# A change to a kernel

A Trainium2 kernel in raw Bass. Each change is traced through the code before it is run; then its result is given, and at the end why.

## The inputs

From the reference program:

~~~python
kernel_name = 'mk_pixart_resid_d1_seqx_r4_2f8f26'
~~~

The reference program's inputs, by name, type and shape:

~~~text
x: float32 [2, 1024, 256]
ctx_1024: float32 [2, 154, 256]
condB_tau: float32 [2]
fside_BxS2_0: float32 [2, 154]
L0_xcond_Wq: float32 [256, 256]
L0_xcond_bq: float32 [256]
L0_xcond_Wk: float32 [256, 256]
L0_xcond_bk: float32 [256]
L0_xcond_Wv: float32 [256, 256]
L0_xcond_bv: float32 [256]
L0_xcond_Wo: float32 [256, 256]
L0_xcond_bo: float32 [256]
L0_ffn_router_w: float32 [256, 8]
L0_ffn_router_b: float32 [8]
L0_ffn_w1: float32 [8, 256, 2048]
L0_ffn_b1: float32 [8, 2048]
L0_ffn_w2: float32 [8, 1024, 256]
L0_ffn_b2: float32 [8, 256]
~~~

## The kernel

This version passes the check below. Parts that the changes do not touch are left out, as marked.

~~~python
from contextlib import ExitStack
import numpy as np
import concourse.bass as bass
from concourse import mybir
ALU = mybir.AluOpType
ACT = mybir.ActivationFunctionType
AX_X = mybir.AxisListType.X
F32 = mybir.dt.float32
BF16 = mybir.dt.bfloat16
I32 = mybir.dt.int32
U32 = mybir.dt.uint32
P = 128
BATCH, SEQ, DIM = 2, 1024, 256
HEADS, HDIM = 16, 16
# ... lines 15 to 18 left out
EXPERTS, HIDDEN = 8, 1024
EPS = 1e-5
SCALE = HDIM ** -0.5
TOKENS = BATCH * SEQ
TILES = TOKENS // P
CHUNK = 512
CHUNKS = TOKENS // CHUNK
CHUNKS_LAST = CHUNKS - 1
TPC = CHUNK // P
KD = DIM // P
GROUPS = HEADS // 4
# ... lines 30 to 45 left out
HALF_BANKS = -(-(HEADS // KD) // HEADS_PER_BANK)
SCORE_BANKS = KD * HALF_BANKS
UNITS_PER_GROUP = 5
UNITS = GROUPS * UNITS_PER_GROUP
EXPERT_W = KD * 2 * HQ + KH * DIM
UP_W = KD * 2 * HQ
# ... lines 52 to 59 stand in the diff
RANK_CONSTANTS_AT = (0, 10)
Q_AT = {1: (-1, 2), 2: (-1, 11), 3: (0, 9)}
TURN_X, PROJECT_0, PROJECT_1, LESS_HIGH_0, LESS_HIGH_1, LESS_MID_0, LESS_MID_1 = 0, 2, 4, 5, 6, 8, 9
HALF = HEADS // KD
PAIRS = len(Q_PARTS)
PROBS = 6
WARM_UPS = 20
# ... lines 67 to 70 left out
def items_of(groups):
    items, tile = [], 0
    for n, full in enumerate(groups):
# ... lines 74 to 84 left out
    return item[1] if item[0] == "full" else FULL_TILES + item[1]
ARRIVALS = list(dict.fromkeys(tile_of(item) for item in FIRST_ITEMS))
def position_of(task, items):
    return items.index(("mixed", task))
def fulls_upto(j, items):
    return sum(item[0] == "full" for item in items[:j + 1])
ROUND_AT = 1.5 * 2.0 ** 30
ROUND_PIECES_AT = ROUND_AT * PIECE / P
MAX_TILES = TOKENS // P
ARGMAX_AT = {0: (CHUNKS_LAST, 2), 1: (CHUNKS_LAST, 6)}
RANK_AT = {0: (CHUNKS_LAST, 3), 1: (CHUNKS_LAST, 7)}
PLACE_AT = {0: (CHUNKS_LAST, 4), 1: (CHUNKS_LAST, 8)}
def constants():
    p = np.arange(P)
    parts = {
        "ident": np.eye(P),
        "rest_rows": ((p[:, None] // 32 == np.arange(4)[None, :]) & (p[:, None] % 32 < REST)) * 1.0,
        "upper": (p[:, None] < p[None, :]) * 1.0,
        "minus_lane": np.tile(-p, (P, 1)),
        "first_expert": np.tile(EXPERTS - np.arange(EXPERTS), (P, 1)),
        "room_rounded": np.tile(ROUND_AT + P * p, (P, 1)),
        "token_number": P * np.arange(TILES)[None, :] + p[:, None] + 1,
# ... lines 107 to 123 left out
    at, spans = 0, {}
# ... lines 125 to 130 left out
def build(nc, x, ctx_t, tau, delta, wq, bq, wk, bk, wv, bv, wo, bo, rw, rb, weights, b1, b2, const, ones, minus_ones, out,
# ... lines 132 to 134 left out
    with ctx:
# ... lines 136 to 139 left out
        def sem(name):
            return ctx.enter_context(nc.semaphore(name))
# ... lines 142 to 145 left out
        def const_of(name):
            return consts[:, SPANS[name][0]:SPANS[name][1]]
        ident = const_of("ident")
# ... lines 149 to 164 left out
        v_rest = sb("v_rest", [P, BATCH, GROUPS, 4, 32], stack=early)
        x_sb = sb("x_sb", [P, TILES, DIM], stack=early)
        row_buf = sb("row_buf", [P, TPC, 2 * DIM], stack=early)
        bo_sb = sb("bo_sb", [P, DIM], stack=early)
        wo_sb = sb("wo_sb", [P, KD, DIM], stack=early)
        rw_sb = sb("rw_sb", [P, KD, EXPERTS], stack=early)
        rb_sb = sb("rb_sb", [P, EXPERTS], stack=early)
# ... lines 172 to 185 left out
        logits = sb("logits", [P, TILES, EXPERTS], stack=early)
# ... lines 187 to 204 left out
        attn_t = sb("attn_t", [P, 2, GROUPS, CHUNK], stack=early)
        inverse = sb("inverse", [P, TPC, HEADS], stack=early)
        attn = sb("attn", [P, TPC, DIM], stack=early)
        attn_nt = sb("attn_nt", [P, TPC, KD, P], stack=early)
        x2n_t = sb("x2n_t", [P, TPC, KD, P], stack=early)
# ... lines 210 to 212 left out
        before = sb("before", [P, CHUNKS, EXPERTS], BF16, early)
# ... lines 214 to 217 left out
        slot_lane = sb("slot_lane", [P, TILES], stack=early)
        room_hot = sb("room_hot", [P, TILES, P], stack=early)
        token_at = sb("token_at", [P, TILES, P], stack=early)
# ... lines 221 to 263 left out
        score_ps, st_ps, o_ps, work_ps = banks[0:2], banks[2:4], banks[4:6], banks[6:8]
# ... lines 265 to 269 left out
        s_x = [sem(f"s_x{c}") for c in range(CHUNKS)]
# ... lines 271 to 285 left out
        q_loaded = [sem(f"q_loaded{c}") for c in range(CHUNKS)]
# ... lines 287 to 311 left out
        x_biased = sem("x_biased")
        o_copied = sem("o_copied")
        on_ready = sem("on_ready")
# ... lines 315 to 340 left out
        x2_done = sem("x2_done")
        ln2_stats = sem("ln2_stats")
        ln2_done = sem("ln2_done")
        x2t_ready = sem("x2t_ready")
        x2t_copied = sem("x2t_copied")
        logits_ready = sem("logits_ready")
        logits_done = sem("logits_done")
        onehot_done = sem("onehot_done")
        before_done = sem("before_done")
        rank_ready = sem("rank_ready")
        rank_read = sem("rank_read")
# ... lines 352 to 357 stand in the diff
        rooms_done = sem("rooms_done")
        info_ready = sem("info_ready")
        routed = sem("routed")
        pieces_placed = sem("pieces_placed")
        pieces_ready = sem("pieces_ready")
        mixed_routed = sem("mixed_routed")
# ... lines 364 to 379 left out
        y_added = sem("y_added")
        block = ctx.enter_context(nc.Block())
        def stack_slot(c):
            return (c + 2) % 3
        def route_due(c, i, table):
            return [chunk for chunk, at in table.items() if (c, i) == at]
# ... lines 386 to 391 stand in the diff
                engine.wait_ge(sem_of, n - back + 1)
        def piece_due(q, j, ahead):
            n = j + ahead
            items = (FIRST_ITEMS if n < ITEMS else LATER_ITEMS) if q == 0 else LATER_ITEMS
            item = items[n % ITEMS]
            return [item[1]] if item[0] == "mixed" and n < ITEMS else []
        def w_piece_free(engine, q, task):
# ... lines 399 to 401 left out
            elif not isinstance(q, int) or q > 0:
                engine.wait_ge(y_ready, ITEMS * q - ITEMS + position_of(MIXED_TILES - 1, LATER_ITEMS) + 1)
        def piece_number(task, at):
            return FULL_TILES + PIECES * task + at
        def weights_of(expert, first, last):
            return w_sb[:, bass.ds(expert, 1), first:last].rearrange("p o n -> p (o n)")
        table_size = QUARTERS * EXPERTS * 2 * HIDDEN_BLOCKS * P
        b1_table = q_parts.rearrange("c d w s -> (c d w s)")[0:table_size].rearrange(
# ... lines 410 to 424 stand in the diff
            return [chunk for chunk, at in table.items() if (c, i) == at]
        def q_ps(c):
            return o_ps if c == 2 else work_ps
        def max_due(c, i):
            return [(c - at[0], m) for m, at in enumerate(MAX_AT) if i == at[1] and 0 <= c - at[0] < CHUNKS]
        def stack_at(h):
            return KD * (h % HALF) + h // HALF
        def score_step(i):
            bank_of, t = divmod(i, TPC)
            m, n = divmod(bank_of, HALF_BANKS)
# ... lines 435 to 439 left out
        def _(sp):
            def load_x(c):
                sp.dma_start(x_sb[:, TPC * c:TPC * (c + 1), :],
# ... lines 443 to 453 left out
            def load_first_q(m):
                for n, part in enumerate(Q_PARTS):
# ... lines 456 to 462 left out
            def load_q(c):
                if c >= 3:
                    sp.wait_ge(st_ready, UNITS * (c - 2))
                for n, part in enumerate(Q_PARTS):
# ... lines 467 to 473 left out
            def load_k(b):
                sp.wait_ge(k_split_done, b + 1)
                for n, part in enumerate(K_PARTS):
# ... lines 477 to 480 left out
            def store_rows(t):
                sp.wait_ge(ln2_done, t + 1)
                sp.dma_start(rows[P * t:P * (t + 1), :], row_buf[:, t % TPC, :]).then_inc(rows_stored[t % TPC], 16)
# ... lines 484 to 502 left out
            sp.dma_start(wo_sb[:, :, :], wo.rearrange("(k p) n -> p k n", p=P)).then_inc(s_out_weights, 16)
            sp.dma_start(rw_sb[:, :, :], rw.rearrange("(k p) n -> p k n", p=P)).then_inc(s_out_weights, 16)
            sp.dma_start(rb_sb[:, :], rb.rearrange("(o n) -> o n", o=1).to_broadcast([P, EXPERTS])).then_inc(s_out_weights, 16)
# ... lines 506 to 510 left out
            sp.dma_start(rows[TOKENS:TOKENS + P, :], row_buf[:, 0, :]).then_inc(zeros_stored, 16)
            for c in range(-1, CHUNKS):
# ... lines 513 to 517 left out
                if c == CHUNKS - 1:
                    sp.wait_ge(st_ready, UNITS * c)
                    sp.wait_ge(max_loaded[1], 16 * CHUNKS)
# ... lines 521 to 524 left out
            sp.wait_ge(st_ready, UNITS * CHUNKS)
            load_experts(0, EXPERTS - 1, EXPERTS)
            sp.wait_ge(pv_done, UNITS * CHUNKS)
# ... lines 528 to 545 left out
        def _(pool):
            pool.memset(row_buf[:, 0, :], 0.0).then_inc(pool_ready, 1)
# ... lines 548 to 551 left out
            def power(var, rstd, mv, t0, n, signal):
                number = n if signal is rstd2_done else 1
                pool.tensor_scalar(var[:, t0:t0 + n], mv[:, t0:t0 + n, 1], EPS, None, ALU.add).then_inc(pool_step, 1)
# ... lines 555 to 564 left out
            def add_bo(t):
# ... lines 566 to 568 left out
                pool.tensor_tensor(x_sb[:, t, :], x_sb[:, t, :], bo_sb[:, :], ALU.add).then_inc(x_biased, 1)
# ... lines 570 to 575 left out
            def token_of(t):
                pool.wait_ge(placed, t // TPC + 1)
                pool.tensor_scalar(token_at[:, t, :], const_of("minus_lane"), slot_lane[:, t:t + 1],
                                   const_of("token_number")[:, t:t + 1], ALU.is_equal, ALU.mult).then_inc(tokens_at, 1)
# ... lines 580 to 592 left out
            mask = const_of("rest_rows")
            wide = mask.rearrange("p (o j q) -> p o j q", o=1, q=1).to_broadcast([P, GROUPS, 4, HDIM])
            for b in range(BATCH):
                pool.wait_ge(v_copied, b + 1)
                pool.tensor_tensor(v_main[:, b, :, 0:HDIM], v_tmp[:, b, 0, :].rearrange("p (h d) -> p h d", d=HDIM),
                                   bv_sb[:, :].rearrange("p (h d) -> p h d", d=HDIM), ALU.add).then_inc(v_done, 1)
                pool.tensor_tensor(v_tmp[:, b, 1, :], v_tmp[:, b, 1, :], bv_sb[:, :], ALU.add).then_inc(v_biased, 1)
                pool.wait_ge(v_biased, b + 1)
                pool.tensor_tensor(v_rest[:, b, :, :, 0:HDIM],
                                   v_tmp[:, b, 1, :].rearrange("p (g j d) -> p g j d", g=GROUPS, j=4), wide,
                                   ALU.mult).then_inc(v_done, 1)
                pool.tensor_copy(v_rest[:, b, :, :, HDIM],
                                 mask.rearrange("p (o j) -> p o j", o=1).to_broadcast([P, GROUPS, 4])).then_inc(v_done, 1)
# ... lines 606 to 619 left out
            for c, i in SCHEDULE:
                for t in due(c, i, RESIDUAL):
                    power2(t)
                for chunk in ln_due(c, i, STATS1_AT):
# ... lines 624 to 626 left out
                    load_ones(1, ones_loaded)
                    load_ones(2, ones_loaded)
                if c == BO_AT[0] and 0 <= i - BO_AT[1] < TILES:
                    add_bo(i - BO_AT[1])
                for n in range(TPC):
                    for chunk in route_due(c, i - n, PLACE_AT):
# ... lines 633 to 639 stand in the diff
            for n in range(TPC):
                pool.wait_ge(rows_stored[n], 16 * CHUNKS)
            def gather(j):
                if j == FULL_TILES:
                    pool.wait_ge(mixed_routed, 1)
                pool.indirect_dma_start(slot_io[:, j, :], None, rows,
# ... lines 646 to 659 left out
            def start_y(j):
                pool.wait_ge(gathered[j], 16)
                y = slot_io[:, j, DIM:2 * DIM]
                if j >= FULL_TILES:
                    pool.wait_ge(b2_loaded[j - FULL_TILES], 16)
                    pool.tensor_tensor(y, y, b2_lane[:, j - FULL_TILES, :], ALU.add).then_inc(y_started, 1)
                else:
                    expert = pool.value_load(tile_expert[0:1, j:j + 1], min_val=0, max_val=EXPERTS - 1)
                    pool.tensor_tensor(y, y, b2_sb[:, bass.ds(expert, 1), :].rearrange("p o n -> p (o n)"),
                                       ALU.add).then_inc(y_started, 1)
# ... lines 670 to 673 left out
            for n, j in enumerate(ARRIVALS):
# ... lines 675 to 694 left out
        def _(pe):
# ... lines 696 to 699 left out
            keep_busy(WARM_UPS, st_ps[0])
# ... lines 701 to 729 left out
            def scores(c, i):
                n = STEPS * c + i
# ... lines 732 to 735 left out
                    pe.wait_ge(ones_loaded, 32)
                if i == 0 and c in (0, 2):
                    pe.wait_ge(k_loaded[c // 2], 16 * (PAIRS + 1))
                if c == 0 and i % (TPC * HALF_BANKS) == 0:
                    pe.wait_ge(first_q_loaded[i // (TPC * HALF_BANKS)], 16 * PAIRS)
                if c > 0 and i == 0:
# ... lines 742 to 750 stand in the diff
                    at = KD * (first + n) + m
                    ins = pe.matmul(score_bank(c, i)[:, CTX * n:CTX * (n + 1)],
                                    q_stack[0:STACK, stack_slot(c), at, P * t:P * (t + 1)],
                                    k_stack[0:STACK, c // 2, at, 0:CTX], start=True, stop=True)
                ins.then_inc(score_ready, 1)
            def turn_max(c, m):
# ... lines 757 to 761 left out
                pe.wait_ge(q_low, KD * (CHUNKS - 1 if c >= 1 else 1))
# ... lines 763 to 767 left out
                turned = work_ps[1][0:3 * HALF, 0:CHUNK // 2].bitcast(BF16)
# ... lines 769 to 772 left out
            def scores_t(c, u):
                n = UNITS * c + u
# ... lines 775 to 777 left out
                if u % (UNITS // KD) == 0:
                    pe.wait_ge(max_loaded[u // (UNITS // KD)], 16 * (c + 1))
                if n >= 2:
                    pe.wait_ge(probs_ready, n - 1)
                g, j = u // UNITS_PER_GROUP, u % UNITS_PER_GROUP - 1
                if j < 0:
                    for j in range(4):
                        ins = pe.matmul(st_ps[n % 2][32 * j:32 * j + 32, :],
                                        k_stack[0:STACK_T, c // 2, stack_at(4 * g + j), HEAD_ROWS:CTX_PAD],
                                        q_stack[0:STACK_T, stack_slot(c), stack_at(4 * g + j), :], start=True, stop=True)
                else:
                    ins = pe.matmul(st_ps[n % 2][:, :], k_stack[0:STACK_T, c // 2, stack_at(4 * g + j), 0:HEAD_ROWS],
                                    q_stack[0:STACK_T, stack_slot(c), stack_at(4 * g + j), :], start=True, stop=True)
                ins.then_inc(st_ready, 1)
            def values_rest(c, g):
                group = GROUPS * c + g
                pe.wait_ge(probs_ready, UNITS_PER_GROUP * group + 1)
                if group == 0:
                    pe.wait_ge(q_low, KD * 2)
                if group >= 2:
                    pe.wait_ge(o_copied, group - 1)
                pe.matmul(o_ps[group % 2][:, :], v_rest[:, c // 2, g, :, :].rearrange("p j n -> p (j n)"),
                          probs[:, UNITS_PER_GROUP * group % PROBS, :], start=True, stop=False,
                          skip_group_check=True).then_inc(pv_done, 1)
            def values(c, g):
                group = GROUPS * c + g
                n = UNITS_PER_GROUP * group + 1
                pe.wait_ge(probs_ready, n + 4)
                for j in range(4):
                    pe.matmul(o_ps[group % 2][32 * j:32 * j + 32, :], v_main[:, c // 2, 4 * g + j, :],
                              probs[:, (n + j) % PROBS, :], start=False, stop=True,
                              skip_group_check=True).then_inc(pv_done, 1)
            def rank(c, ps):
                pe.wait_ge(onehot_done, c + 1)
                pe.wait_ge(before_done, c + 1)
                if c == 0:
                    pe.wait_ge(max_done, STEPS * CHUNKS)
# ... lines 815 to 821 left out
                if c == CHUNKS - 1:
# ... lines 823 to 827 left out
                          start=True, stop=False)
                for t in range(TPC - 1):
                    pe.matmul(ranks[:, EXPERTS * (t + 1):].rearrange("p (t e) -> p t e", e=EXPERTS), ones_b[:, :],
                              all_tiles(onehot_b[:, TPC * c + t, :], TPC - 1 - t), start=False, stop=False)
                pe.matmul(ranks.rearrange("p (t e) -> p t e", e=EXPERTS), ones_b[:, :], all_tiles(before[:, c, :], TPC),
                          start=False, stop=True).then_inc(rank_ready, 1)
# ... lines 834 to 850 stand in the diff
                    pe.wait_ge(probs_ready, UNITS * CHUNKS)
                pe.wait_ge(q_low, KD * (CHUNKS - 1))
                for g in range(GROUPS):
                    ins = pe.transpose(out_ps(t)[0][:, P * g:P * (g + 1)],
                                       attn_t[:, c % 2, g, P * (t % TPC):P * (t % TPC + 1)], ident)
                ins.then_inc(o_turned, 1)
            def turn_on(t):
                pe.wait_ge(on_ready, t + 1)
                if t == TILES - 1:
                    pe.wait_ge(rank_read, CHUNKS - 1)
                if t > 0 and t % TPC == 0:
                    pe.wait_ge(x2t_copied, t)
                elif t % TPC >= 2 and t < TILES - TPC:
                    pe.wait_ge(x2t_copied, t - 1)
                pe.wait_ge(mt_copied, min(KD * (t // TPC + 2), KD * CHUNKS))
                for k in range(KD):
                    ins = pe.transpose(out_ps(t)[1][:, P * k:P * (k + 1)], attn[:, t % TPC, P * k:P * (k + 1)], ident)
# ... lines 868 to 879 stand in the diff
                pe.wait_ge(ln2_done, t + 1)
                if t % TPC == TPC - 1:
                    pe.wait_ge(mt_copied, min(KD * (t // TPC + 2) + 1, KD * CHUNKS))
                if t % TPC < TPC - 1 and t < TILES - TPC:
                    pe.wait_ge(on_copied, t + 2)
                if t == TILES - 1:
                    pe.wait_ge(first_copied, 1)
                for k in range(KD):
                    ins = pe.transpose(out_ps(t)[1][:, P * k:P * (k + 1)], row_buf[:, t % TPC, P * k:P * (k + 1)], ident)
# ... lines 889 to 903 stand in the diff
                for m in range(KD):
                    for k in range(KD):
                        ins = pe.matmul(ps[m][:, 0:CTX_PAD], wk_by_digit[:, k, P * m:P * (m + 1)], ctx_sb[:, k, b, :],
                                        start=(k == 0), stop=(k == KD - 1))
                    ins.then_inc(k_ready, 1)
            pe.wait_ge(s_ident, 16)
            turn_x(0)
            pe.wait_ge(wk_ready, KD)
            project_k(0, score_ps)
# ... lines 913 to 916 left out
            for b in range(BATCH):
                for k in range(KD):
                    ins = pe.matmul(st_ps[b][:, 0:DIM], ctx_sb[:, k, b, 0:HEAD_ROWS], wv_sb[:, k, :],
                                    start=(k == 0), stop=(k == KD - 1))
                for j in range(4):
                    for k in range(KD):
                        ins = pe.matmul(st_ps[b][32 * j:32 * j + 32, DIM:2 * DIM], ctx_sb[:, k, b, HEAD_ROWS:CTX_PAD],
# ... lines 924 to 926 left out
            for c, i in SCHEDULE:
                for at, do in ((TURN_X, turn_x), (PROJECT_0, lambda chunk: project_q(chunk, 0)),
                               (PROJECT_1, lambda chunk: project_q(chunk, 1)),
                               (LESS_HIGH_0, lambda chunk: less(chunk, 0, 0)), (LESS_HIGH_1, lambda chunk: less(chunk, 1, 0)),
                               (LESS_MID_0, lambda chunk: less(chunk, 0, 1)), (LESS_MID_1, lambda chunk: less(chunk, 1, 1))):
                    for chunk in q_due(c, i, at):
                        do(chunk)
                if c + 1 < CHUNKS:
# ... lines 935 to 943 stand in the diff
                    rank(chunk, score_ps[0])
                for chunk, m in max_due(c, i):
                    turn_max(chunk, m)
                for at, step in ((ROUTE, route), (TURN_O, turn_o), (PROJECT, project_out), (TURN_X2, turn_x2),
                                 (TURN_ON, turn_on)):
                    for t in due(c, i, at):
# ... lines 950 to 952 left out
            rank(CHUNKS - 2, out_ps(TILES - 1)[1])
# ... lines 954 to 959 left out
            collect(0, FIRST_COLLECTED, out_ps(TILES - 1)[1], True, True).then_inc(first_ready, 1)
# ... lines 961 to 964 left out
            rank(CHUNKS - 1, score_ps[0])
            pe.wait_ge(s_b1, 16)
            pe.transpose(o_ps[1][:, 0:P], b1_sb[:, :, :].rearrange("p a m -> p (a m)"), ident).then_inc(b1_turned, 1)
            collect(FIRST_COLLECTED, TILES - TPC, work_ps[1], True, False)
            keep_busy(BUSY_BEFORE_REST, o_ps[0])
            collect(TILES - TPC, TILES, work_ps[1], False, True).then_inc(rest_ready, 1)
            keep_busy(BUSY_BEFORE_ROOMS, o_ps[0])
            pe.wait_ge(rooms_done, 2)
            pe.matmul(st_ps[0][:, 0:FULL_TILES], room_tokens[:, :], room_to_slot[:, :], start=True,
# ... lines 974 to 1085 left out
        def _(act):
# ... lines 1087 to 1109 left out
            def load_first_high(m, pairs):
                act.wait_ge(q_high, m + 1)
                for n, part in enumerate(Q_PARTS):
# ... lines 1113 to 1115 left out
            def copy_max(c, m):
# ... lines 1117 to 1119 left out
                act.activation(max_t[0:3 * HALF, m, :], work_ps[1][0:3 * HALF, 0:CHUNK // 2].bitcast(BF16),
# ... lines 1121 to 1125 left out
            def exps(c, u):
                n = UNITS * c + u
# ... lines 1128 to 1130 left out
                act.activation(probs[:, n % PROBS, :], st_ps[n % 2][:, :], ACT.Exp, scale=SCALE).then_inc(probs_ready, 1)
            def copy_o(c, g):
                group = GROUPS * c + g
                act.wait_ge(pv_done, UNITS_PER_GROUP * (group + 1))
                if c >= 2:
                    act.wait_ge(o_turned, TPC * (c - 1))
                act.activation(attn_t[:, c % 2, g, :], o_ps[group % 2][:, :], ACT.Copy).then_inc(o_copied, 1)
            def copy_on(t):
# ... lines 1139 to 1141 left out
                act.activation(attn_nt[:, t % TPC, :, :].rearrange("p k n -> p (k n)"), out_ps(t)[1][:, 0:DIM],
                               ACT.Copy).then_inc(on_copied, 1)
            def copy_x2(t):
# ... lines 1145 to 1147 left out
                act.activation(x2n_t[:, t % TPC, :, :].rearrange("p k n -> p (k n)"), out_ps(t)[1][:, 0:DIM],
# ... lines 1149 to 1165 left out
            for b in range(BATCH):
                act.wait_ge(v_ready, b + 1)
                act.activation(v_tmp[:, b, :, :].rearrange("p w n -> p (w n)"), st_ps[b][:, :],
                               ACT.Copy).then_inc(v_copied, 1)
            for c, i in SCHEDULE:
                for t in due(c, i, COPY_ON):
                    copy_on(t)
                for t in due(c, i, COPY_X2):
# ... lines 1174 to 1176 left out
                    load_max(chunk, m)
                for at, do in ((TURN_X, copy_xt), (PROJECT_0, lambda chunk: q_highs(chunk, 0)),
                               (PROJECT_1, lambda chunk: q_highs(chunk, 1)),
                               (LESS_HIGH_0, lambda chunk: q_mids(chunk, 0)), (LESS_HIGH_1, lambda chunk: q_mids(chunk, 1)),
                               (LESS_MID_0, lambda chunk: q_lows(chunk, 0)), (LESS_MID_1, lambda chunk: q_lows(chunk, 1))):
                    for chunk in q_due(c, i, at):
# ... lines 1183 to 1189 stand in the diff
            for t in range(TILES - TPC, TILES):
                copy_on(t)
            act.wait_ge(first_ready, 1)
            act.activation(first_tokens[:, :], out_ps(TILES - 1)[1][:, 0:P], ACT.Copy).then_inc(first_copied, 1)
            for t in range(TILES - TPC, TILES):
                copy_x2(t)
# ... lines 1196 to 1259 left out
        def _(dve):
# ... lines 1261 to 1275 left out
            def stats1_of(c):
                dve.wait_ge(s_x[c], 16)
                for t in range(TPC * c, TPC * (c + 1)):
                    step(dve.bn_stats(stats1[:, t, :], x_sb[:, t, :]))
# ... lines 1280 to 1283 left out
            def norm1(c):
# ... lines 1285 to 1287 left out
                for t in range(TPC):
                    n = TPC * c + t
                    ins = dve.tensor_scalar(xn[:, c % 2, t, :], x_sb[:, n, :], mv1[:, n, 0:1], rstd1[:, n:n + 1],
                                            ALU.subtract, ALU.mult)
                ins.then_inc(ln1_done, 1)
            def rest_of_first_q(m):
                dve.wait_ge(q_high, m + 1)
                dve.scalar_tensor_tensor(q_rest[:, m, :], work_ps[m][:, :], bq_sb[:, m:m + 1], q_split[:, 0, m, 0, :],
                                         ALU.add, ALU.subtract).then_inc(q_rest_done, 1)
# ... lines 1297 to 1301 left out
            def scale_k(b, ps):
                for m in range(KD):
                    dve.wait_ge(k_ready, KD * b + m + 1)
                    ins = dve.tensor_scalar(k_full[:, b, m, :], ps[m][:, 0:CTX_PAD], bk_sb[:, m:m + 1], tau_sb[:, b:b + 1],
                                            ALU.add, ALU.mult)
# ... lines 1307 to 1320 left out
            scale_k(0, score_ps)
# ... lines 1322 to 1330 left out
            dve.tensor_scalar(minus_ident_b[:, :], ident, -1.0, None, ALU.mult).then_inc(minus_ready, 1)
            norm1(2)
            dve.tensor_copy(ident_b, ident).then_inc(ident_ready, 1)
            def rank_constants():
                dve.wait_ge(s_consts, 16)
                step(dve.tensor_copy(upper_b[:, :], const_of("upper")))
                step(dve.memset(ones_b[:, :], 1.0))
                dve.tensor_scalar(before[:, 0, :], const_of("room_start"), 1.0 / P, None, ALU.mult).then_inc(before_done, 1)
            def maxes(c, i):
                n = STEPS * c + i
# ... lines 1341 to 1345 left out
            def split_max(c, m):
                dve.wait_ge(max_done, STEPS * c + STEPS // KD * (m + 1))
# ... lines 1348 to 1351 left out
            def normalise(t):
                dve.wait_ge(o_turned, t + 1)
                o = out_ps(t)[0][:, :].rearrange("p (h n) -> p h n", n=32)
# ... lines 1355 to 1358 left out
                dve.tensor_tensor(attn[:, t % TPC, :].rearrange("p (h d) -> p h d", d=HDIM), o[:, :, 0:HDIM],
                                  inverse[:, t % TPC, :].rearrange("p (h o) -> p h o", o=1).to_broadcast([P, HEADS, HDIM]),
                                  ALU.mult).then_inc(on_ready, 1)
            def residual(t):
                dve.wait_ge(proj_ready, t + 1)
                if t == 0:
                    dve.wait_ge(zeros_stored, 16)
                dve.wait_ge(x_biased, t + 1)
# ... lines 1367 to 1373 stand in the diff
                step(dve.bn_stats(stats2[:, t, :], row_buf[:, t % TPC, DIM:2 * DIM]))
                settle()
                dve.bn_aggr(mv2[:, t, :], stats2[:, t, :]).then_inc(ln2_stats, 1)
            def norm2(t):
                dve.wait_ge(rstd2_done, t + 1)
                dve.tensor_scalar(row_buf[:, t % TPC, 0:DIM], row_buf[:, t % TPC, DIM:2 * DIM], mv2[:, t, 0:1],
                                  rstd2[:, t:t + 1], ALU.subtract, ALU.mult).then_inc(ln2_done, 1)
            def logits_of(t):
# ... lines 1382 to 1388 stand in the diff
                return ap.rearrange("p (o e) -> p o e", o=1).to_broadcast([P, TPC, EXPERTS])
            def argmax(c):
                at = slice(TPC * c, TPC * (c + 1))
                dve.wait_ge(logits_done, TPC * (c + 1))
                step(dve.tensor_reduce(best[:, at], logits[:, at, :], AX_X, ALU.max))
                settle()
                step(dve.tensor_tensor(key[:, :, :], logits[:, at, :], wide_e(best[:, at]), ALU.is_equal))
                settle()
                step(dve.tensor_tensor(key[:, :, :], key[:, :, :], row_e(const_of("first_expert")), ALU.mult))
# ... lines 1398 to 1400 left out
                dve.tensor_tensor(onehot_b[:, at, :], row_e(const_of("first_expert")), wide_e(best[:, at]),
                                  ALU.is_equal).then_inc(onehot_done, 1)
            def count_before(c):
                dve.wait_ge(onehot_done, c)
                step(dve.tensor_reduce(chunk_count[:, :], onehot_b[:, TPC * (c - 1):TPC * c, :].rearrange("p t e -> p e t"),
                                       AX_X, ALU.add))
# ... lines 1407 to 1409 left out
                dve.tensor_tensor(before[:, c, :], before[:, c - 1, :], chunk_count[:, :], ALU.add).then_inc(before_done, 1)
            def place_of(c, ps):
                at = slice(TPC * c, TPC * (c + 1))
                dve.wait_ge(rank_ready, c + 1)
                dve.tensor_tensor(place[:, :, :], ps[:, 0:TPC * EXPERTS].rearrange("p (t e) -> p t e", e=EXPERTS),
                                  onehot_b[:, at, :], ALU.mult).then_inc(rank_read, 1)
                dve.wait_ge(rank_read, c + 1)
                step(dve.tensor_reduce(slot[:, at], place[:, :, :], AX_X, ALU.add))
                settle()
                step(dve.tensor_scalar(room[:, at], slot[:, at], -(P - 1) / 2, ROUND_AT, ALU.add, ALU.add))
                settle()
                dve.scalar_tensor_tensor(slot_lane[:, at], room[:, at], ROUND_AT, slot[:, at], ALU.subtract,
                                         ALU.subtract).then_inc(placed, 1)
            def hots_of(c):
                for t in range(TPC * c, TPC * (c + 1)):
                    dve.tensor_scalar(room_hot[:, t, :], const_of("room_rounded"), room[:, t:t + 1], None,
                                      ALU.is_equal).then_inc(rooms_hot, 1)
            for c, i in SCHEDULE:
                for at, do in ((LOGITS, logits_of), (NORMALISE, normalise), (RESIDUAL, residual), (NORM2, norm2)):
                    for t in due(c, i, at):
                        do(t)
                if c + 1 < CHUNKS:
                    maxes(c + 1, i)
                    if (i + 1) % (STEPS // KD) == 0:
                        split_max(c + 1, i // (STEPS // KD))
                for t in due(c, i, RESIDUAL):
                    stats2_of(t)
                for chunk in route_due(c, i, ARGMAX_AT):
                    argmax(chunk)
                    count_before(chunk + 1)
                for chunk in route_due(c, i, PLACE_AT):
                    place_of(chunk, score_ps[0])
                    hots_of(chunk)
                for chunk in ln_due(c, i, STATS1_AT):
# ... lines 1444 to 1448 left out
            argmax(CHUNKS - 2)
            count_before(CHUNKS - 1)
            for t in range(TILES - TPC, TILES):
                normalise(t)
            place_of(CHUNKS - 2, out_ps(TILES - 1)[1])
# ... lines 1454 to 1458 left out
            hots_of(CHUNKS - 2)
            for t in range(TILES - TPC // 2, TILES):
                norm2(t)
            for t in range(TILES - TPC, TILES):
                logits_of(t)
# ... lines 1464 to 1469 stand in the diff
            step(dve.scalar_tensor_tensor(minus_left[:, :], rounded[:, :], ROUND_AT, totals, ALU.subtract, ALU.subtract))
            step(dve.scalar_tensor_tensor(full_rows[:, :], rounded[:, :], ROUND_AT, const_of("room_start"),
                                          ALU.subtract, ALU.subtract))
            settle()
            step(dve.scalar_tensor_tensor(left_key[:, :], minus_left[:, :], float(EXPERTS), const_of("first_expert"),
                                          ALU.mult, ALU.add))
            step(dve.tensor_reduce(all_full[:, :], full_rows[:, :], AX_X, ALU.add))
# ... lines 1477 to 1481 left out
            step(dve.tensor_scalar(may_follow[:, :], all_full[:, :], -1.0 / P, float(FULL_TILES), ALU.mult, ALU.add))
            settle()
            step(dve.tensor_reduce(left_rank[:, :], longer[:, :, :], AX_X, ALU.add))
# ... lines 1485 to 1489 left out
            step(dve.scalar_tensor_tensor(spans[:, 0:2, :], twice(own_tile[:, :]), float(P), twice(full_rows[:, :]),
                                          ALU.mult, ALU.add))
            settle()
            masks = const_of("of_expert").rearrange("p (w e) -> p w e", e=EXPERTS)
            step(dve.tensor_tensor(span_of[:, 0:2, :], spans[:, 0:2, :], masks[:, 0:2, :], ALU.mult))
            settle()
            step(dve.tensor_reduce(room_span[:, 0:2], span_of[:, 0:2, :], AX_X, ALU.add))
            settle()
            step(dve.tensor_tensor(room_used[:, :], room_span[:, 1:2], const_of("within_room"), ALU.is_gt))
            settle()
            dve.tensor_scalar(room_to_slot[:, :], const_of("slot_less_within"), room_span[:, 0:1], room_used[:, 0:1],
                              ALU.is_equal, ALU.mult).then_inc(rooms_done, 1)
            dve.wait_ge(rest_ready, 1)
            dve.wait_ge(first_copied, 1)
            dve.tensor_tensor(room_tokens[:, :], work_ps[1][:, 0:P], first_tokens[:, :], ALU.add).then_inc(rooms_done, 1)
# ... lines 1505 to 1509 left out
            step(dve.tensor_tensor_scan(last_slot[:, :], const_of("one8"), spans[:, 0, :], 0.0, ALU.mult, ALU.add))
            settle()
            ended_of(ended[:, :, :], const_of("slot_start")[0:1, :], last_slot[0:1, :])
            def rows_of(token_of, first, last):
# ... lines 1514 to 1516 left out
                step(dve.scalar_tensor_tensor(spare[:, :, first:last], both(token_of), 0.0,
                                              const_of("spare_row").rearrange("p (w j) -> p w j", w=2)[:, :, first:last],
                                              ALU.is_equal, ALU.mult))
                settle()
                return dve.scalar_tensor_tensor(slot_row[:, :, first:last], both(token_of), -1.0, spare[:, :, first:last],
                                                ALU.add, ALU.add)
            dve.wait_ge(info_ready, 1)
            rows_of(st_ps[0][:, 0:FULL_TILES], 0, FULL_TILES).then_inc(routed, 1)
            step(dve.tensor_reduce(expert_f[:, :], ended[:, :, :], AX_X, ALU.add))
# ... lines 1526 to 1528 left out
            step(dve.tensor_scalar(left_rounded[:, :], minus_left[:, :], -(PIECE - 1) / 2, -ROUND_PIECES_AT, ALU.add, ALU.add))
            step(dve.tensor_scalar(minus_split[:, :], own_tile[:, :], 0.0, -1.0, ALU.is_equal, ALU.mult))
            step(dve.scalar_tensor_tensor(spans[:, 3, :], own_tile[:, :], float(TOKENS), full_rows[:, :], ALU.mult, ALU.add))
            settle()
            step(dve.scalar_tensor_tensor(spans[:, 2, :], left_rounded[:, :], ROUND_PIECES_AT, minus_split[:, :],
                                          ALU.add, ALU.mult))
            settle()
            step(dve.tensor_tensor(span_of[:, 2:4, :], spans[:, 2:4, :], masks[:, 2:4, :], ALU.mult))
            settle()
            step(dve.tensor_reduce(room_span[:, 2:4], span_of[:, 2:4, :], AX_X, ALU.add))
            settle()
            step(dve.tensor_tensor(room_left[:, :], room_span[:, 3:4], const_of("within_room"), ALU.is_equal))
            settle()
            dve.tensor_scalar(room_to_piece[:, :, :, :].rearrange("p a b u -> p (a b u)"), const_of("piece_less_part"),
                              room_span[:, 2:3], room_left[:, 0:1], ALU.is_equal, ALU.mult).then_inc(pieces_placed, 1)
            step(dve.tensor_tensor_scan(last_piece[:, :], const_of("one8"), spans[:, 2, :], 0.0, ALU.mult, ALU.add))
            settle()
            ended_of(pieces_ended[:, :, :], const_of("piece_start")[0:1, :], last_piece[0:1, :])
            ended_of(lanes_ended[:, :, :], const_of("lane_piece"), last_piece[:, :])
            settle()
            step(dve.tensor_reduce(piece_f[:, :], pieces_ended[:, :, :], AX_X, ALU.add))
            step(dve.tensor_reduce(lane_f[:, :], lanes_ended[:, :, :], AX_X, ALU.add))
# ... lines 1551 to 1555 left out
            step(dve.tensor_tensor(lane_row[:, :, 0:QUARTERS],
                                   lane_f[:, :].rearrange("p (u o) -> p u o", o=1).to_broadcast([P, MIXED_TILES, QUARTERS]),
                                   const_of("bias_row").rearrange("p (o k) -> p o k", o=1).to_broadcast([P, MIXED_TILES, QUARTERS]),
                                   ALU.add))
# ... lines 1560 to 1566 left out
            def bias(q, j, items, first):
# ... lines 1568 to 1571 left out
                if kind == "full":
                    b1_now = b1_sb[:, bass.ds(first + experts[number], 1), :].rearrange("p o (m n) -> p (o m) n", n=1)
                    dve.tensor_tensor(hidden[:, ring(j), :, :], h_ps[ring(j)][:, :].rearrange("p (m n) -> p m n", n=P),
                                      b1_now.to_broadcast([P, HIDDEN_BLOCKS, P]), ALU.add).then_inc(biased, 1)
                else:
                    dve.wait_ge(b1_loaded, 16 * MIXED_TILES * q + 16 * number + 16)
                    dve.tensor_tensor(hidden[:, ring(j), :, :].rearrange("p m n -> p (m n)"), h_ps[ring(j)][:, :],
                                      b1_lane[:, :], ALU.add).then_inc(biased, 1)
            def gated(n, j, items):
                kind, number = items[j]
                dve.wait_ge(gate_ready, n + 1)
                if kind == "full":
                    slot_used(y_ready, dve, n, j)
                    dve.tensor_tensor(act_ut[:, ring(j), :, :], hidden[:, ring(j), 0:KH, :], gate[:, ring(j), :, :],
                                      ALU.mult).then_inc(u_ready, 1)
                else:
                    dve.tensor_tensor(act_u[:, :, :], hidden[:, ring(j), 0:KH, :], gate[:, ring(j), :, :],
                                      ALU.mult).then_inc(u_mixed, 1)
# ... lines 1590 to 1599 left out
            def add_y(n, j, items):
# ... lines 1601 to 1605 left out
                dve.tensor_tensor(y, y_ps[ring(j)][:, 0:DIM], y, ALU.add).then_inc(y_added, 1)
# ... lines 1607 to 1641 left out
def kernel(**inputs):
# ... lines 1643 to 1674 left out
    args.append(nc.dram_tensor("q_parts", (CHUNKS, DIM, 3, CHUNK), BF16).ap())
# ... lines 1676 to 1681 left out
~~~

## The check

Each version is built for the chip and then run in the instruction-level simulator with its race detector on. The run must end, and the outputs must be finite and agree with the reference within bounds. A version can fail by a data race, a semaphore race, a deadlock, NaN or inf, wrong values, a read of memory that it has not written, or a refusal by the build. The simulator fills memory that was never written with NaN and refuses most reads of bytes that still belong to an earlier tile. The race detector takes semaphore waits and drains, with what follows from them, as order. Queue order serves between TensorE's matmuls and transposes, except in the row-tile case below; on another engine it does not order a compute instruction's write after an earlier compute instruction's read, whatever the distance. It also counts as data races, when nothing orders them, two engines on one PSUM bank and 32-partition quadrant, reads included; two matmuls from different row tiles of one tiling mode into one bank and quadrant; and two Pool instructions in which different Q7 cores both read or both write the same 16 partitions, the cores being counted from each operand's start partition. A wait on an engine's compute instruction covers its earlier compute instructions. Most reads of SBUF or PSUM bytes last written under another tensor's name are refused, padding included.

## Change 1, to the kernel above

~~~diff
--- before.py
+++ after.py
@@ -52,8 +52,21 @@
 EARLY_EXPERTS = 2
 MAX_AT = ((-1, 20), (0, 1))
 UNIT_AT = 3
-OUT_PERIOD = 4
-TURN_O, NORMALISE, TURN_ON, COPY_ON, PROJECT, RESIDUAL, NORM2, TURN_X2, COPY_X2, ROUTE, LOGITS = 2, 3, 4, 5, 5, 6, 8, 10, 11, 12, 13
+VALUES_AFTER = 1
+REST_AFTER = 1
+GROUP_STEPS = 5
+FOUR_BANKS = 24
+TURN_O = ((2, 6, 10, 14), (2, 6, 10, 14))
+NORMALISE = ((3, 7, 11, 15), (3, 7, 11, 15))
+TURN_ON = ((4, 8, 12, 16), (4, 8, 12, 16))
+COPY_ON = ((5, 9, 13, 17), (5, 9, 13, 17))
+PROJECT = ((5, 9, 13, 17), (5, 9, 13, 17))
+RESIDUAL = ((6, 10, 14, 18), (6, 10, 14, 18))
+NORM2 = ((8, 12, 16, 20), (8, 12, 16, 20))
+TURN_X2 = ((10, 14, 18, 22), (10, 14, 18, 22))
+COPY_X2 = ((11, 15, 19, 23), (11, 15, 19, 23))
+ROUTE = ((12, 16, 20, 24), (12, 16, 20, 24))
+LOGITS = ((13, 17, 21, 25), (13, 17, 21, 25))
 STATS1_AT = {3: (0, 2)}
 NORM1_AT = {3: (0, 6)}
 BO_AT = (0, 7)
@@ -352,6 +365,7 @@
         placed = sem("placed")
         rooms_hot = sem("rooms_hot")
         tokens_at = sem("tokens_at")
+        own_tokens_at = sem("own_tokens_at")
         first_ready = sem("first_ready")
         first_copied = sem("first_copied")
         rest_ready = sem("rest_ready")
@@ -386,6 +400,8 @@
         def out_ps(t):
             n = t % TPC if t >= TILES - TPC else 0
             return (work_ps, score_ps, st_ps, o_ps)[n]
+        def proj_ps(t):
+            return work_ps[1][:, DIM:2 * DIM] if t < TILES - TPC else out_ps(t)[0][:, 0:DIM]
         def slot_used(sem_of, engine, n, j):
             back = next(d for d in range(1, ITEMS + 1) if ring((j - d) % ITEMS) == ring(j))
             if not isinstance(n, int) or n >= back:
@@ -410,15 +426,16 @@
             "(r n) -> r n", r=QUARTERS * EXPERTS).bitcast(F32)
         b2_table = b2.rearrange("(e n) -> e n", n=DIM)
         STEPS = SCORE_BANKS * TPC
-        SCHEDULE = [(c, i) for c in range(-1, CHUNKS) for i in range(STEPS)] + [(CHUNKS, 0), (CHUNKS, 1)]
-        def due(c, i, step):
-            chunk, n = divmod(STEPS * (c - 1) + i - step, STEPS)
-            return [TPC * chunk + n // OUT_PERIOD] if 0 <= chunk < CHUNKS - 1 and n in range(0, TPC * OUT_PERIOD, OUT_PERIOD) else []
+        SCHEDULE = [(c, i) for c in range(-1, CHUNKS) for i in range(STEPS)] + [(CHUNKS, 0), (CHUNKS, 1), (CHUNKS, 2)]
+        def due(c, i, steps):
+            return [TPC * chunk + n for chunk in range(CHUNKS - 1) for n, at in enumerate(steps[chunk // (CHUNKS - 2)])
+                    if STEPS * (chunk + 1) + at == STEPS * c + i]
         def score_bank(c, i):
-            return (score_ps + st_ps)[i % 4] if c == 0 else score_ps[i % 2]
+            return (score_ps + st_ps)[i % 4] if c == 0 and i < FOUR_BANKS else score_ps[i % 2]
         def unit_due(c, i, lag):
-            chunk, unit = divmod(STEPS * c + i - UNIT_AT - lag, STEPS)
-            return [(chunk, unit)] if 0 <= chunk < CHUNKS and unit < UNITS else []
+            chunk, at = divmod(STEPS * c + i - UNIT_AT - lag, STEPS)
+            group, unit = divmod(at, GROUP_STEPS)
+            return [(chunk, UNITS_PER_GROUP * group + unit)] if 0 <= chunk < CHUNKS and unit < UNITS_PER_GROUP and group < GROUPS else []
         def q_due(c, i, step):
             return [chunk for chunk, at in Q_AT.items() if STEPS * c + i == STEPS * at[0] + at[1] + step]
         def ln_due(c, i, table):
@@ -633,7 +650,9 @@
                         token_of(TPC * chunk + n)
             for t in range(TILES - TPC, TILES, 2):
                 power2_pair(t)
-            for t in range(TILES - 2 * TPC, TILES):
+            for t in range(TILES - 2 * TPC, TILES - TPC):
+                token_of(t)
+            for t in range(TILES - TPC // 2, TILES):
                 token_of(t)
             pool.wait_ge(routed, 1)
             pool.wait_ge(zeros_stored, 16)
@@ -742,9 +761,9 @@
                     pe.wait_ge(q_loaded[c], 16 * PAIRS)
                 if n == 2:
                     pe.wait_ge(v_copied, BATCH)
-                if c == 0 and n >= 4:
+                if 4 <= n < FOUR_BANKS + 2:
                     pe.wait_ge(max_done, n - 3)
-                if c > 0:
+                if n >= FOUR_BANKS + 2:
                     pe.wait_ge(max_done, n - 1)
                 t, m, first, heads = score_step(i)
                 for n in range(heads):
@@ -834,17 +853,20 @@
             def collect(first, last, ps, begins, ends):
                 for t in range(first, last):
                     pe.wait_ge(rooms_hot, t + 1)
-                    pe.wait_ge(tokens_at, t + 1)
+                    if t < TILES - TPC:
+                        pe.wait_ge(tokens_at, t + 1)
+                    elif t < TILES - TPC // 2:
+                        pe.wait_ge(own_tokens_at, t - (TILES - TPC) + 1)
+                    else:
+                        pe.wait_ge(tokens_at, t - TPC // 2 + 1)
                     ins = pe.matmul(ps[:, 0:P], room_hot[:, t, :], token_at[:, t, :], start=(begins and t == first),
                                     stop=(ends and t == last - 1))
                 return ins
             def turn_o(t):
                 c = t // TPC
                 pe.wait_ge(o_copied, GROUPS * (c + 1))
-                if t > 0 and t % TPC == 0:
-                    pe.wait_ge(logits_done, t)
-                elif t > 0 and c < CHUNKS - 1:
-                    pe.wait_ge(x2_done, t)
+                if 0 < t <= TILES - TPC:
+                    pe.wait_ge(on_ready, t)
                 if c == CHUNKS - 1:
                     pe.wait_ge(rank_read, CHUNKS - 2)
                     pe.wait_ge(max_done, STEPS * CHUNKS)
@@ -868,12 +890,17 @@
                 ins.then_inc(on_turned, 1)
             def project_out(t):
                 pe.wait_ge(on_copied, t + 1)
-                if t % TPC >= 2 and t < TILES - TPC:
-                    pe.wait_ge(logits_done, t - 1)
+                if t < TILES - TPC:
+                    if t > 0:
+                        pe.wait_ge(x2_done, t)
+                    if t > 0 and t % TPC == 0:
+                        pe.wait_ge(logits_done, t)
+                    if t % TPC >= 2:
+                        pe.wait_ge(logits_done, t - 1)
                 if t == 0:
                     pe.wait_ge(s_out_weights, 48)
                 for k in range(KD):
-                    ins = pe.matmul(out_ps(t)[0][:, 0:DIM], attn_nt[:, t % TPC, k, :], wo_sb[:, k, :],
+                    ins = pe.matmul(proj_ps(t), attn_nt[:, t % TPC, k, :], wo_sb[:, k, :],
                                     start=(k == 0), stop=(k == KD - 1))
                 ins.then_inc(proj_ready, 1)
             def turn_x2(t):
@@ -889,15 +916,14 @@
                 ins.then_inc(x2t_ready, 1)
             def route(t):
                 pe.wait_ge(x2t_copied, t + 1)
-                if t % TPC < TPC - 2 and t < TILES - TPC:
-                    pe.wait_ge(on_ready, t + 3)
-                elif t < TILES - TPC:
-                    pe.wait_ge(x2_done, TPC * (t // TPC + 1))
-                    pe.wait_ge(logits_done, t)
+                if t < TILES - TPC:
+                    pe.wait_ge(x2_done, min(t + 2, TPC * (t // TPC + 1)))
+                    if t % TPC == TPC - 1:
+                        pe.wait_ge(logits_done, t)
                 else:
                     pe.wait_ge(x2_done, t + 1)
                 for k in range(KD):
-                    ins = pe.matmul(out_ps(t)[0][:, 0:EXPERTS], x2n_t[:, t % TPC, k, :], rw_sb[:, k, :],
+                    ins = pe.matmul(proj_ps(t)[:, 0:EXPERTS], x2n_t[:, t % TPC, k, :], rw_sb[:, k, :],
                                     start=(k == 0), stop=(k == KD - 1))
                 ins.then_inc(logits_ready, 1)
             def project_k(b, ps):
@@ -935,9 +961,10 @@
                     scores(c + 1, i)
                 for chunk, unit in unit_due(c, i, 0):
                     scores_t(chunk, unit)
-                for chunk, unit in unit_due(c, i, 1):
+                for chunk, unit in unit_due(c, i, REST_AFTER):
                     if unit % UNITS_PER_GROUP == 0:
                         values_rest(chunk, unit // UNITS_PER_GROUP)
+                for chunk, unit in unit_due(c, i, VALUES_AFTER):
                     if unit % UNITS_PER_GROUP == UNITS_PER_GROUP - 1:
                         values(chunk, unit // UNITS_PER_GROUP)
                 for chunk in route_due(c, i, RANK_AT):
@@ -1183,7 +1210,7 @@
                         do(chunk)
                 for chunk, unit in unit_due(c, i, 0):
                     exps(chunk, unit)
-                for chunk, unit in unit_due(c, i, 1):
+                for chunk, unit in unit_due(c, i, VALUES_AFTER):
                     if unit % UNITS_PER_GROUP == UNITS_PER_GROUP - 1:
                         copy_o(chunk, unit // UNITS_PER_GROUP)
             act.activation(sigmoid_of[:, :], minus_half[:, 0:1], ACT.Sigmoid)
@@ -1367,7 +1394,7 @@
                 if t >= TPC:
                     dve.wait_ge(rows_stored[t % TPC], 16 * (t // TPC))
                     dve.wait_ge(x2t_ready, t - TPC + 1)
-                dve.tensor_tensor(row_buf[:, t % TPC, DIM:2 * DIM], out_ps(t)[0][:, 0:DIM], x_sb[:, t, :],
+                dve.tensor_tensor(row_buf[:, t % TPC, DIM:2 * DIM], proj_ps(t), x_sb[:, t, :],
                                   ALU.add).then_inc(x2_done, 1)
             def stats2_of(t):
                 dve.wait_ge(x2_done, t + 1)
@@ -1382,7 +1409,7 @@
                 dve.wait_ge(logits_ready, t + 1)
                 if t == 0:
                     dve.wait_ge(s_out_weights, 48)
-                dve.tensor_tensor(logits[:, t, :], out_ps(t)[0][:, 0:EXPERTS], rb_sb[:, :], ALU.add).then_inc(logits_done, 1)
+                dve.tensor_tensor(logits[:, t, :], proj_ps(t)[:, 0:EXPERTS], rb_sb[:, :], ALU.add).then_inc(logits_done, 1)
             def wide_e(ap):
                 return ap.rearrange("p (t o) -> p t o", o=1).to_broadcast([P, TPC, EXPERTS])
             def row_e(ap):
@@ -1464,6 +1491,10 @@
             argmax(CHUNKS - 1)
             place_of(CHUNKS - 1, score_ps[0])
             hots_of(CHUNKS - 1)
+            dve.wait_ge(placed, CHUNKS)
+            for t in range(TILES - TPC, TILES - TPC // 2):
+                dve.tensor_scalar(token_at[:, t, :], const_of("minus_lane"), slot_lane[:, t:t + 1],
+                                  const_of("token_number")[:, t:t + 1], ALU.is_equal, ALU.mult).then_inc(own_tokens_at, 1)
             totals = score_ps[0][:, TPC * EXPERTS:(TPC + 1) * EXPERTS]
             step(dve.tensor_scalar(rounded[:, :], totals, -(P - 1) / 2, ROUND_AT, ALU.add, ALU.add))
             settle()
~~~

### Trace

1. The diff, hunk by hunk.
 - Constants: `OUT_PERIOD` goes, each output stage becomes a pair of 4-tuples; `VALUES_AFTER`, `REST_AFTER`, `GROUP_STEPS`, `FOUR_BANKS` are new.
 - New semaphore `own_tokens_at`.
 - New `proj_ps(t)`: columns 256:512 of `work_ps[1]` for t < 12, else `out_ps(t)[0][:, 0:256]`.
 - `SCHEDULE` gains `(CHUNKS, 2)`; `due`, `score_bank`, `unit_due` are rewritten.
 - Pool's `token_of` tail skips tiles 12 and 13.
 - `scores` gets new `max_done` thresholds.
 - `collect` waits `tokens_at` or `own_tokens_at`.
 - `turn_o` waits `on_ready` instead of `logits_done`/`x2_done`.
 - `project_out` and `route` get new waits and write `proj_ps`; `residual` and `logits_of` read it.
 - The PE loop splits `values_rest` from `values`; ACT's `copy_o` uses `VALUES_AFTER`.
 - DVE writes `token_at` for tiles 12 and 13.

2. Schedule. TOKENS is 2048, TILES 16, TPC 4, CHUNKS 4. The constants behind `SCORE_BANKS` are left out; `FOUR_BANKS = 24` suits a STEPS of 24. Old `due` with TURN_O = 2 put n = 0, 1, 2, 3 at steps 2, 6, 10, 14 of the next chunk; the new tuple says the same. `steps[chunk // 2]` indexes 0, 0, 1 for chunks 0 to 2, so no index runs over. `unit_due` with 5 steps for 5 units gives unit = at for at < 20, as before. `REST_AFTER` and `VALUES_AFTER` are both 1, so the PE order is unchanged. LOGITS reaches 25, which is (4, 1) for chunk 2; (4, 2) adds nothing in the printed tables.

3. Do the new `scores` thresholds free a bank too early? n = 24 writes `score_ps[0]`, last used at n = 20; it needs `max_done` 21 and waits n - 3 = 21. n = 25 needs 22 and waits 22. n = 26 reuses n = 24's bank and waits 25. `scores_t(0, 0)` at (0, 3) writes `st_ps[0]`, last scored at n = 22; `scores(1, 3)`, n = 27, has waited for 26 before it on the same queue. Closed by `if n >= FOUR_BANKS + 2`.

4. Token work. Pool produces tiles 0 to 7, 8 to 11, then 14 and 15: 14 increments. `collect` for t = 14 waits `t - TPC // 2 + 1` = 13, for t = 15 waits 14. DVE gives tile 12 increment 1 and tile 13 increment 2, matching `t - 12 + 1`. `dve.wait_ge(placed, CHUNKS)` orders the `slot_lane` read after its write, which the Trainium skill requires even within VectorE. The operands are SBUF, with two fp32 [P, 1] scalars: legal.

5. PE order in one chunk, with tiles 0 to 3 of chunk 0 (steps at c = 1). Within a step the order is ROUTE, TURN_O, PROJECT, TURN_X2, TURN_ON. So: 4 turn_on(0); 5 project(0); 6 turn_o(1); 8 turn_on(1); 9 project(1); 10 turn_o(2), turn_x2(0); 12 route(0), turn_on(2); 13 project(2); 14 turn_o(3), turn_x2(1).
 All of turn_on, project, turn_x2 and route now write bank `work_ps[1]`: the first and third in columns 0:256, the others in 256:512. The Trainium skill's page on PSUM says that collisions go by bank and quadrant, and that disjoint columns do not help. Every DVE read of `proj_ps` must therefore be ordered against each later PE write to either half.

6. turn_on(1) against residual(0), which reads columns 256:512. turn_on(1) waits `on_ready` 2, from normalise(1) at DVE step 7. residual(0) is at DVE step 6, earlier on the same engine, and the wait covers it. This one closes. project(1) also waits `x2_done` 1 and `on_copied` 2.

7. turn_x2(0) against residual(1). After project(1) at step 9, residual(1) runs at DVE step 10 and reads `work_ps[1][:, 256:512]`. turn_x2(0) then transposes into `out_ps(0)[1]`, which is `work_ps[1][:, 0:256]`. Its waits are `ln2_done` 1 and `on_copied` 2 (`pe.wait_ge(on_copied, t + 2)`). `ln2_done` 1 is norm2(0), DVE step 8, before residual(1). `on_copied` is ACT's copy_on(1), which does not depend on residual(1).
 Does something earlier on the PE queue cover it? turn_o(2) at step 10 formerly waited `x2_done` 2, which is residual(1) itself. The new line `pe.wait_ge(on_ready, t)` waits 2, normalise(1) at DVE step 7. `scores(2, 10)` waits `max_done` n - 1, whose last item is the maxes of DVE step 8, also before residual(1). `scores_t` waits `probs_ready`, an ACT count from exponentials that do not need residual(1); its remaining lines 775 to 777 are left out. No printed wait orders the transpose after the read.

8. Might residual(1) instead be ordered after turn_x2(0)? It waits `proj_ready` 2 and `x_biased` 2 for t = 1, plus `rows_stored` and `x2t_ready` only when t >= TPC. Nothing there names turn_x2(0). The pair is unordered in both directions, PE write against DVE read in one bank, all quadrants.

9. The same question for route(0) and turn_on(2). route(0) at step 12 writes `proj_ps(0)[:, 0:8]`; logits_of(0) reads it at DVE step 13. turn_on(2), later in step 12, writes columns 0:256 of that bank after waiting `on_ready` 3 (normalise(2), DVE step 11) and `x2t_copied` 1. Neither covers logits_of(0). The `logits_done` wait stands only in project_out(2), at step 13, after the turn_on. A second unordered pair. turn_x2(1) against residual(2) at step 14 and turn_x2(2) against residual(3) at step 18 repeat step 7's pattern.

10. Can a cycle hang it first? project_out(2) waits `logits_done` 1; route(0) precedes it on PE, and DVE's earlier items include normalise(2), residual(1) and norm2(1), whose producers precede. route(0)'s `x2_done` 2 needs project(1), already issued. turn_o(12) waits `on_ready` 12, given in the loop. No cycle appears.

11. Accumulation bits: project's two matmuls, k = 0 with start and k = 1, are adjacent on PE, so no other start clears the bank between them. Numerics do not break through that route.

12. Weighing: schedule, score thresholds and token counts hold. The move of the projection into the bank of the transposes leaves DVE reads unordered with PE writes, and `turn_o` loses the `x2_done` wait that would have ordered turn_x2(0). The first such pair is turn_x2(0) with residual(1), at step 10 of chunk 1, unordered on every schedule by the printed waits; turn_on(2) with logits_of(0) follows. The forecast is a PSUM bank race.

Verdict before the run: it fails with a data race (chance of passing: 5 in 100).

### Result

The version failed with a data race.

~~~text
PsumBankConflict: PSUM bank conflict (core 0): DVE READ(bank7) and the earlier PE WRITE(bank7) both use PSUM bank 7, partitions 0-31, and nothing orders them: the earlier instruction is PE instruction #376 and engine DVE is only synchronized with PE instructions through #367.
Prior Instruction I-1435 :  PE Matmult out=[dt.float32@bank7_set+128:[[512, 128], [1, 128]]] in=[dt.float32@consts_set:[[854, 128], [1, 128]], dt.float32@row_buf_set+128:[[2048, 128], [1, 128]]] start_tensor_calc=True stop_tensor_calc=True is_transpose=True tile_size=(128, 128) tile_position=(0, 0)  update:S[x2t_ready]++1
Current Instruction I-5514 : DVE TensorTensor wait:S[x_biased]>=2 out=[dt.float32@row_buf_set+768:[[2048, 128], [1, 256]]] in=[dt.float32@bank7_set+256:[[512, 128], [1, 256]], dt.float32@x_sb_set+256:[[4096, 128], [1, 256]]] op=AluOpType.add  update:S[x2_done]++1
~~~

## Trying a fix

Step 7 found it: PE #376 (I-1435) is turn_x2(0), the DVE read at `x_biased` 2 (I-5514) is residual(1), in bank 7. Each PE write there must wait for the last reader; step 9's pair, turn_x2(3), route(2) and `turn_max` (likely) lack one too.

~~~diff
--- before.py
+++ after.py
@@ -780,4 +780,6 @@
                     pe.wait_ge(mt_copied, KD * c + m)
                 pe.wait_ge(q_low, KD * (CHUNKS - 1 if c >= 1 else 1))
+                if m == KD - 1 and c >= 2:
+                    pe.wait_ge(logits_done, TPC * (c - 1))
                 if m == 0 and phase >= 1:
                     pe.wait_ge(on_copied, TPC * phase)
@@ -885,4 +887,5 @@
                 elif t % TPC >= 2 and t < TILES - TPC:
                     pe.wait_ge(x2t_copied, t - 1)
+                    pe.wait_ge(logits_done, t - 1)
                 pe.wait_ge(mt_copied, min(KD * (t // TPC + 2), KD * CHUNKS))
                 for k in range(KD):
@@ -908,6 +911,9 @@
                 if t % TPC == TPC - 1:
                     pe.wait_ge(mt_copied, min(KD * (t // TPC + 2) + 1, KD * CHUNKS))
+                    if t < TILES - TPC:
+                        pe.wait_ge(logits_done, t)
                 if t % TPC < TPC - 1 and t < TILES - TPC:
                     pe.wait_ge(on_copied, t + 2)
+                    pe.wait_ge(x2_done, t + 2)
                 if t == TILES - 1:
                     pe.wait_ge(first_copied, 1)
@@ -919,4 +925,6 @@
                 if t < TILES - TPC:
                     pe.wait_ge(x2_done, min(t + 2, TPC * (t // TPC + 1)))
+                    if t % TPC == TPC - 2:
+                        pe.wait_ge(mt_copied, min(KD * (t // TPC + 2) + 1, KD * CHUNKS))
                     if t % TPC == TPC - 1:
                         pe.wait_ge(logits_done, t)
~~~

Each write into bank 7 for tiles below 12 now follows the last DVE or ACT read there, which also separates the two engines' reads. Every awaited read depends only on PE work issued earlier, and the tail tiles get no new wait, so no cycle appears. The remaining risk lies in left-out lines: where `copy_max` stands on ACT, the other waits of `turn_max`, and a wait elsewhere that leaned on the removed `x2_done`. A pass is likely. Chance of passing: 82 in 100.

The patched version passed the check.

In `turn_x2`, `pe.wait_ge(x2_done, t + 2)` is the wait that orders the reported pair. The run bears out the added waits as a set; none was tested alone, and the patched version was not run on a chip. The patch cures the fault and keeps the projection in `work_ps[1]`. It gives up overlap: `turn_on(2)` now waits for `logits_of(0)`. That makes the `logits_done` wait for t % TPC >= 2 in `project_out` redundant. The wait in `turn_max` rests on a guess at its left-out lines. No further printed place needs mending.

## Why change 1 failed

The deciding rule is bank and quadrant, not columns; it comes from the check and the Trainium skill's PSUM page. Before the change the projection stood in `work_ps[0]`, apart from the transposes of `turn_x2` in `work_ps[1]`, and `turn_o(2)` waited `x2_done` 2 ahead of `turn_x2(0)`.

On a chip. A chip could give wrong results too: the page reports `PSUM_COLLISION` and wrong reads when a TensorE write and a VectorE read overlap in time.

The trace in hindsight. The forecast was right. Step 7 decided it, and step 8 showed the other direction free.

One wording is false, in step 9: "The `logits_done` wait stands only in project_out(2)". `project_out(3)` waits `logits_done` 2, `route(3)` waits 3, and other tiles wait too. `project_out(2)` is merely the first to cover `logits_of(0)`, and it comes after `turn_on(2)`, so the pair stays unordered by the printed waits; no run showed it alone.

Step 2 takes STEPS = 24 from `FOUR_BANKS`, its parts being left out. Step 7 notes that lines of `scores_t` are left out; the message settles that nothing there ordered the pair. The patched version orders step 9's pair with `logits_done` t - 1 in `turn_on`.

To carry over. When a matmul output moves into the spare columns of a PSUM bank that other TensorE work fills in the same quadrants, check that every engine's read of either half is ordered against each write to the other half and against each other engine's read of it, and recheck any wait the same change removes.
